# Cross-attention block followed by a top-2 mixture-of-experts feed-forward layer

A Trainium2 kernel in raw Bass, and a series of changes to it. Each change is traced through the code, then its result is given.

The attention part runs 37 steps, and the lags `LAG_B`, `LAG_C` and `LAG_D` let one step work on several batches at different stages. Sync moves data, the tensor engine fills PSUM, the scalar and vector engines drain it, and Pool computes row scales, low halves and the normalised attention output. Shared PSUM tensors such as `ps_p` and `ps_t` are used several times per step, and `uses` turns a step and a use index k into the semaphore count that proves an earlier use done. Three-slot buffers such as `xt`, `cT` and `va` rotate by batch number. The expert part walks eight experts in pairs, with five chunks per expert, and prepares the next expert's weights and slot lists during the current expert's chunks.

## The inputs

The reference program's inputs, by name, type and shape:

~~~text
x: float32 [32, 256, 256]
ctx_1024: float32 [32, 256, 256]
g_xattn: float32 [1]
g_ffn: float32 [1]
L0_xattn_Wq: float32 [256, 256]
L0_xattn_bq: float32 [256]
L0_xattn_Wk: float32 [256, 256]
L0_xattn_bk: float32 [256]
L0_xattn_Wv: float32 [256, 256]
L0_xattn_bv: float32 [256]
L0_xattn_Wo: float32 [256, 256]
L0_xattn_bo: float32 [256]
L0_ffn_router_w: float32 [8, 256]
L0_ffn_wg: float32 [8, 256, 1024]
L0_ffn_wu: float32 [8, 256, 1024]
L0_ffn_wd: float32 [8, 1024, 256]
~~~

## The kernel

This version passes the check below. Parts that the changes do not touch are left out, as marked.

~~~python
from contextlib import ExitStack
import concourse.bass as bass
from concourse import mybir
P = 128
F32 = mybir.dt.float32
F16 = mybir.dt.float16
I32 = mybir.dt.int32
U32 = mybir.dt.uint32
ALU = mybir.AluOpType
ACT = mybir.ActivationFunctionType
AX_X = mybir.AxisListType.X
B, S, D = 32, 256, 256
H, HD = 16, 16
N = B * S
E, F = 8, 1024
K = 2
CAP = int(1.25 * N / E)
T = N // P
TC = S // P
KC = D // P
HM = H // KC
FC = F // P
EPS = 1e-5
QK_SCALE = 16.0
M_SCALE = QK_SCALE * QK_SCALE
SM_SCALE = 1.0 / HD ** 0.5
KROWS = 96
MROW = KROWS
ROW = D + E
SPARE = P
SLOTS = CAP // P
KEPT = 100.0
PRO, TRIPS, NBUF = 6, 8, 3
LAG_B, LAG_C, LAG_D = 1, 2, 4
STEPS = B + LAG_D + 1
T_USES = (0, 0, LAG_D)
P_USES = (0, 0, LAG_D, LAG_B)
M_USES = (LAG_B + 1, LAG_D + 1, LAG_B)
def due(n):
    return not isinstance(n, int) or n > 0
def active(i, lag):
    return not isinstance(i, int) or 0 <= i - lag < B
def uses(i, lags, k):
    if isinstance(i, int):
        return sum(min(max(i - lag, 0), B) for lag in lags) + sum(active(i, lag) for lag in lags[:k])
    return i * len(lags) + (k - sum(lags))
def run(eng, step):
    for i in range(PRO):
        step(i, i % NBUF, i // NBUF)
    with eng.Fori(0, TRIPS) as trip:
        for r in range(NBUF):
            step(trip * NBUF + (PRO + r), r, trip + PRO // NBUF)
    for i in range(PRO + TRIPS * NBUF, STEPS):
        step(i, i % NBUF, i // NBUF)
def lagged(r, turn, lag):
    q = (r - lag) // NBUF
    return (r - lag) % NBUF, turn + q
def wide(ap, n):
    return ap.unsqueeze(1).to_broadcast([ap.shape[0], n, ap.shape[1]])
def attention(nc, dram, wsel, ident, raw):
    x, ctx, out, rows, rsum, rinv = (dram[k] for k in ("x", "ctx", "out", "rows", "rsum", "rinv"))
    NPT = 4
    with ExitStack() as es:
        def sb(name, shape, dt=F32):
            return es.enter_context(nc.sbuf_tensor(name, shape, dt))
        def pb(name):
            return es.enter_context(nc.psum_tensor(name, [P, 512], F32))
        def sem(name):
            return es.enter_context(nc.semaphore(name))
# ... lines 70 to 205 left out
        N_CONST = 16 * (3 + H + 1 + 2 * KC + 3)
        POOL_CONSTS = 6
        FIXED = 5
        DVE_CONSTS = 6
        def token_rows(t, b, width):
            return t[bass.ts(b, TC), :, 0:width].rearrange("c p n -> p c n")
        block = es.enter_context(nc.Block())
        def alone(eng):
            eng.sem_inc(waited, 1)
        @block.sync
        def _(sp):
            for dst, src in ((wq_raw, dram["wq"]), (wk_raw, dram["wk"]), (wv_sb, dram["wv"])):
                sp.dma_start(dst[:], src.rearrange("(c p) n -> p c n", p=P)).then_inc(const_in, 16)
            for s in range(H):
                c, g, j = s // 8, (s // 4) % 2, s % 4
                p0 = 32 * j + HD * g
                sp.dma_start(wo_sb[p0:p0 + HD, c, :], dram["wo"][s * HD:(s + 1) * HD, :]).then_inc(const_in, 16)
            sp.dma_start(rt_rows[:], dram["router"]).then_inc(const_in, 16)
            with nc.allow_non_contiguous_dma(reason="256 bias values onto partitions, once"):
                for dst, src in ((bq_raw, dram["bq"]), (bk_raw, dram["bk"])):
                    for a in range(KC):
                        sp.dma_start(dst[:, a:a + 1], src[a * P:(a + 1) * P].rearrange("(m d) -> d m", m=HM)
                                     .unsqueeze(2)).then_inc(const_in, 16)
            for dst, src in ((bv_sb, dram["bv"]), (bo_sb, dram["bo"]), (g_raw, dram["g_xattn"])):
                sp.dma_start(dst[:], src.partition_broadcast(P)).then_inc(const_in, 16)
            sp.dma_start(xt[:, 0, :, :], token_rows(x, 0, D)).then_inc(x_in[0], 16)
            sp.dma_start(ct[:, 0, :, :], token_rows(ctx, 0, D)).then_inc(c_in[0], 16)
            def step(i, r, turn):
                if active(i, -1):
                    if due(i - 1):
                        sp.wait_ge(z_done, i - 1)
                    alone(sp)
                    sp.dma_start(xt[:, (r + 1) % NBUF, :, :], token_rows(x, i + 1, D)).then_inc(x_in[(r + 1) % NBUF], 16)
                    if due(i - 1):
                        sp.wait_ge(t_mm, uses(i - 2, T_USES, 1) + 1)
                    alone(sp)
                    sp.dma_start(ct[:, (r + 1) % NBUF, :, :], token_rows(ctx, i + 1, D)).then_inc(c_in[(r + 1) % NBUF], 16)
                if active(i, LAG_C + 1):
                    b = i - LAG_C - 1
                    rr, _ = lagged(r, turn, LAG_C + 1)
                    sp.wait_ge(u_done, 2 * b + 2)
                    for g in range(2):
                        sp.dma_start(rsum.rearrange("(j a c q) -> a j c q", j=4, a=2, c=KC)[g],
                                     u[HD:P:32, g:4:2, :]).then_inc(den_out, 16)
                    if due(b - 2):
                        sp.wait_ge(an_done, b - 2)
                    for g in range(2):
                        for j in range(4):
                            p0 = 32 * j + HD * g
                            sp.dma_start(uc[p0:p0 + HD, rr, :, :], u[32 * j:32 * j + HD, g:4:2, :]).then_inc(uc_in, 16)
                    sp.wait_ge(den_out, 32 * (b + 1))
                    if due(b):
# ... lines 258 to 260 left out
                if active(i, LAG_B + 1):
                    b = i - LAG_B - 1
                    rr, _ = lagged(r, turn, LAG_B + 1)
                    sp.wait_ge(m_out, uses(i, M_USES, 0) + 1)
                    alone(sp)
                    sp.dma_start(qa[rr][MROW:MROW + 1, :, 1, :], mrow[:, 1, :]).then_inc(m_stack[1], 16)
# ... lines 267 to 308 left out
                if active(i, LAG_C + 1):
# ... lines 310 to 319 left out
                    sp.dma_start(rb[:, rr, :, :], rinv.rearrange("(j n) -> j n", j=8).unsqueeze(1)
                                 .to_broadcast([8, HD, KC * S])).then_inc(rb_in, 16)
            run(sp, step)
            for n in range(PREP):
# ... lines 324 to 328 left out
        def _(pool):
# ... lines 330 to 336 left out
            nc.gpsimd.memset(mhalf[:], -0.5).then_inc(const_pool, 1)
            nc.gpsimd.memset(va[:, :, :, :, HD:2 * HD], 1.0).then_inc(const_pool, 1)
            pool.wait_ge(const_pool, POOL_CONSTS)
            pool.wait_ge(const_dve, DVE_CONSTS)
            def row_scales(b):
                pool.wait_ge(mv1_done, b + 1)
                if due(b):
                    pool.wait_ge(z_done, b)
                nc.gpsimd.tensor_tensor(ve1[:], mv1[:, :, 1], eps_sb[:], ALU.add).then_inc(ve1_done, 1)
                pool.wait_ge(ve1_done, b + 1)
                nc.gpsimd.tensor_tensor(rs1[:], ve1[:], mhalf[:], ALU.pow).then_inc(rs1_done, 1)
            row_scales(0)
            def fixed_rows(n):
                pool.wait_ge(rs1_done, n + 1)
                count = 0
                for t, row0, row1, value in ((qa[n], 32, 64, 0.0), (ka[n], 32, 64, 0.0), (qa[n], 64, 96, 0.0),
                                             (ka[n], 64, 96, 0.0), (ka[n], MROW, MROW + 1, -M_SCALE)):
                    if count:
                        pool.wait_ge(fixed[n], count)
                    if value:
                        nc.gpsimd.memset(t[row0:row1, :, :, :], value).then_inc(fixed[n], 1)
                    else:
                        nc.gpsimd.memset(t[row0:row1, :, :, :].bitcast(F32), 0.0).then_inc(fixed[n], 1)
                    count += 1
                pool.wait_ge(fixed[n], count)
            def step(i, r, turn):
                if isinstance(i, int) and i < NBUF:
                    fixed_rows(i)
                if active(i, LAG_D):
                    b = i - LAG_D
                    rr, _ = lagged(r, turn, LAG_D)
                    pool.wait_ge(uc_in, 128 * (b + 1))
                    pool.wait_ge(rb_in, 16 * (b + 1))
                    if due(b):
                        pool.wait_ge(p_mm, uses(i - 1, P_USES, 2) + 1)
                    nc.gpsimd.tensor_tensor(an[:], uc[:, rr, :, :], rb[:, rr, :, :], ALU.mult).then_inc(an_done, 1)
                    pool.wait_ge(xr_in, 16 * (b + 1))
                    if due(b):
                        pool.wait_ge(x1_done, b)
                    nc.gpsimd.tensor_tensor(xb[:], xr[:], wide(bo_g[:], TC), ALU.add).then_inc(xb_done, 1)
                if active(i, 0):
                    pool.wait_ge(qh_done, i + 1)
                    if due(i):
                        pool.wait_ge(q_stack, 48 * i)
                    nc.gpsimd.tensor_tensor(ql[:], q32[:], qh[:], ALU.subtract).then_inc(ql_done, 1)
                    pool.wait_ge(kh_done, i + 1)
                    if due(i):
                        pool.wait_ge(k_stack, 48 * i)
                    nc.gpsimd.tensor_tensor(kl[:], k32[:], kh[:], ALU.subtract).then_inc(kl_done, 1)
                if active(i, LAG_D):
                    b = i - LAG_D
                    pool.wait_ge(mv2_done, b + 1)
                    if due(b):
                        pool.wait_ge(z2_done, b)
                    nc.gpsimd.tensor_tensor(ve2[:], mv2[:, :, 1], eps_sb[:], ALU.add).then_inc(ve2_done, 1)
                    pool.wait_ge(ve2_done, b + 1)
                    nc.gpsimd.tensor_tensor(rs2[:], ve2[:], mhalf[:], ALU.pow).then_inc(rs2_done, 1)
                if active(i, -1):
                    row_scales(i + 1)
            run(pool, step)
        @block.tensor
        def _(pe):
            pe.wait_ge(const_pool, POOL_CONSTS)
            pe.wait_ge(const_in, N_CONST)
            for c in range(KC):
# ... lines 402 to 404 left out
            def transposes(src):
                for kc in range(KC):
                    for c in range(TC):
                        last = nc.tensor.transpose(ps_t[:, kc * S + c * P:kc * S + (c + 1) * P],
                                                   src[:, c, kc * P:(kc + 1) * P], ident[:])
                return last
            def step(i, r, turn):
# ... lines 412 to 414 left out
                def free(out_sem, lags, k):
                    n = uses(i, lags, k)
                    if due(n):
                        pe.wait_ge(out_sem, n)
                def scores(s):
                    if s == 0:
                        pe.wait_ge(q_stack, 48 * (bB + 1))
                        pe.wait_ge(k_stack, 48 * (bB + 1))
                    n = H * bB + s - 1
                    if due(n):
# ... lines 425 to 454 left out
                def max_rows(k, half, b):
                    free(m_out, M_USES, k)
                    pe.wait_ge(mx_done, H * b + HM * (half + 1))
                    for c in range(TC):
                        last = nc.tensor.transpose(ps_m[0:HM, c * P:(c + 1) * P],
                                                   mx[:, c, half * HM:(half + 1) * HM], ident[:])
                    last.then_inc(m_mm, 1)
                for s in range(H + 2):
# ... lines 463 to 466 left out
                    if s == 0 and active(i, 0):
                        pe.wait_ge(z_done, i + 1)
                        free(t_out, T_USES, 0)
                        transposes(z).then_inc(t_mm, 1)
                    if s == 2 and active(i, LAG_B + 1):
                        max_rows(0, 1, bB - 1)
                    if s == 2 and active(i, 0):
                        pe.wait_ge(t_out, uses(i, T_USES, 0) + 1)
                        free(p_out, P_USES, 0)
                        for m in range(KC):
                            for c in range(KC):
                                last = nc.tensor.matmul(ps_p[:, m * S:(m + 1) * S], wq_sb[:, c, m * P:(m + 1) * P], zT[:, c, :],
                                                        start=(c == 0), stop=(c == KC - 1))
                        last.then_inc(p_mm, 1)
                    if s == 2 and active(i, 0):
                        pe.wait_ge(c_in[r], 16 * (turn + 1))
                        free(t_out, T_USES, 1)
                        transposes(ct[:, r]).then_inc(t_mm, 1)
                    if s == 5 and active(i, 0):
                        pe.wait_ge(t_out, uses(i, T_USES, 1) + 1)
                        free(p_out, P_USES, 1)
                        for m in range(KC):
                            for c in range(KC):
                                last = nc.tensor.matmul(ps_p[:, m * S:(m + 1) * S], wk_sb[:, c, m * P:(m + 1) * P], cT[:, r, c, :],
                                                        start=(c == 0), stop=(c == KC - 1))
                        last.then_inc(p_mm, 1)
                    if s == 9 and active(i, LAG_D):
                        pe.wait_ge(an_done, bD + 1)
                        free(p_out, P_USES, 2)
                        for c in range(TC):
                            for kc in range(KC):
                                last = nc.tensor.matmul(ps_p[:, c * D:(c + 1) * D], an[:, kc, c * P:(c + 1) * P],
                                                        wo_sb[:, kc, :], start=(kc == 0), stop=(kc == KC - 1))
                        last.then_inc(p_mm, 1)
                    if s == 10 and active(i, LAG_B):
                        max_rows(2, 0, bB)
                    if s == 14 and active(i, LAG_B):
                        free(p_out, P_USES, 3)
                        for c in range(TC):
                            for kc in range(KC):
                                last = nc.tensor.matmul(ps_p[:, c * D:(c + 1) * D], cT[:, rB, kc, c * P:(c + 1) * P],
                                                        wv_sb[:, kc, :], start=(kc == 0), stop=(kc == KC - 1))
                        last.then_inc(p_mm, 1)
                    if s == 15 and active(i, LAG_D):
                        pe.wait_ge(z2_done, bD + 1)
                        free(t_out, T_USES, 2)
                        transposes(zr).then_inc(t_mm, 1)
                    if s == 4 and active(i, LAG_D + 1):
                        pe.wait_ge(t_out, uses(i - 1, T_USES, 2) + 1)
                        free(m_out, M_USES, 1)
                        for c in range(TC):
# ... lines 518 to 525 left out
        def _(act):
# ... lines 527 to 529 left out
            def step(i, r, turn):
                bB, bC, bD = i - LAG_B, i - LAG_C, i - LAG_D
                def max_out(k, half, b):
                    act.wait_ge(m_mm, uses(i, M_USES, k) + 1)
                    if due(b):
                        act.wait_ge(m_stack[half], 16 * b)
                    nc.scalar.activation(mrow[:, half, :], ps_m[0:HM, 0:S], ACT.Copy,
                                         scale=1.0 / M_SCALE).then_inc(m_out, 1)
                def biased(k, dst, bias, reused):
                    act.wait_ge(p_mm, uses(i, P_USES, k) + 1)
                    if due(i):
                        act.wait_ge(reused, i)
                    for m in range(KC):
                        last = nc.scalar.activation(dst[:, m, :], ps_p[:, m * S:(m + 1) * S], ACT.Identity,
                                                    bias=bias[:, m:m + 1], scale=QK_SCALE)
                    last.then_inc(p_out, 1)
                for s in range(H + 2):
                    if s < H and active(i, LAG_C):
                        act.wait_ge(k_sc, H * bC + s + 1)
                        n = H * bC + s + 1 - NPT
                        if due(n):
                            act.wait_ge(pv_done, n)
                        nc.scalar.activation(pT[:, s % NPT, :, :], ps_k[s % 2][:].rearrange("p (c q) -> p c q", c=TC),
                                             ACT.Exp, scale=SM_SCALE / M_SCALE).then_inc(p_done, 1)
                    if s == 0 and active(i, 0):
                        act.wait_ge(t_mm, uses(i, T_USES, 0) + 1)
                        if due(i):
                            act.wait_ge(p_mm, uses(i - 1, P_USES, 0) + 1)
                        nc.scalar.copy(zT[:], ps_t[:].rearrange("p (c q) -> p c q", c=KC)).then_inc(t_out, 1)
                    if s == 2 and active(i, LAG_B + 1):
                        max_out(0, 1, bB - 1)
                    if s == 3 and active(i, 0):
                        act.wait_ge(t_mm, uses(i, T_USES, 1) + 1)
                        if due(i - 2):
                            act.wait_ge(p_mm, uses(i - 2, P_USES, 3) + 1)
                        nc.scalar.copy(cT[:, r, :, :], ps_t[:].rearrange("p (c q) -> p c q", c=KC)).then_inc(t_out, 1)
                    if s == 3 and active(i, 0):
                        biased(0, q32, bq_sb, ql_done)
                    if s == 6 and active(i, 0):
                        biased(1, k32, bk_sb, kl_done)
                    if s == 11 and active(i, LAG_B):
                        max_out(2, 0, bB)
                    if s in (9, 17) and active(i, LAG_C):
                        half = 0 if s == 9 else 1
                        act.wait_ge(pv_done, H * bC + HM * (half + 1))
                        if half == 0 and due(bC):
                            act.wait_ge(uc_in, 128 * bC)
                            act.wait_ge(den_out, 32 * bC)
                        nc.scalar.copy(u[:, 2 * half:2 * half + 2, :],
                                       ps_v[:].rearrange("p (g q) -> p g q", g=2)).then_inc(u_done, 1)
                    if s == 16 and active(i, LAG_D):
                        act.wait_ge(t_mm, uses(i, T_USES, 2) + 1)
                        if due(bD):
                            act.wait_ge(m_mm, uses(i, M_USES, 1) + 1)
                        nc.scalar.copy(z2T[:], ps_t[:].rearrange("p (c q) -> p c q", c=KC)).then_inc(t_out, 1)
                    if s == 6 and active(i, LAG_D + 1):
                        b = bD - 1
                        act.wait_ge(ntop_done, b + 1)
                        if due(b):
                            act.wait_ge(w2_done, b)
                        for c in range(TC):
                            last = nc.scalar.activation(ex[:, c, :], top[:, c, :], ACT.Exp,
# ... lines 592 to 595 left out
        def _(dve):
# ... lines 597 to 611 left out
            def row_moments(b, r, turn):
                dve.wait_ge(x_in[r], 16 * (turn + 1))
                for c in range(TC):
                    last = nc.vector.bn_stats(st1[:, c, :], xt[:, r, c, :])
                last.then_inc(st1_done, 1)
                dve.wait_ge(st1_done, b + 1)
                alone(dve)
                for c in range(TC):
                    last = nc.vector.bn_aggr(mv1[:, c, :], st1[:, c, :])
                last.then_inc(mv1_done, 1)
            def normed(b, r):
                dve.wait_ge(rs1_done, b + 1)
                if due(b):
                    dve.wait_ge(t_mm, uses(b - 1, T_USES, 0) + 1)
                for c in range(TC):
                    last = nc.vector.tensor_scalar(z[:, c, :], xt[:, r, c, :], mv1[:, c, 0:1], rs1[:, c:c + 1],
                                                   ALU.subtract, ALU.mult)
                last.then_inc(z_done, 1)
            row_moments(0, 0, 0)
            normed(0, 0)
            def step(i, r, turn):
# ... lines 633 to 656 left out
                def weights(b):
                    dve.wait_ge(ex_done, b + 1)
                    nc.vector.scalar_tensor_tensor(out=dn0[:], in0=esum[:], scalar=1e-6, in1=ex[:, :, 1],
                                                   op0=ALU.mult, op1=ALU.add).then_inc(dn0_done, 1)
                    dve.wait_ge(dn0_done, b + 1)
                    nc.vector.tensor_scalar(dn[:], dn0[:], 1.0, None, ALU.add).then_inc(dn_done, 1)
                    dve.wait_ge(dn_done, b + 1)
                    nc.vector.reciprocal(w12[:, :, 0], dn[:]).then_inc(w1_done, 1)
                    dve.wait_ge(w1_done, b + 1)
                    nc.vector.tensor_tensor(w12[:, :, 1], ex[:, :, 1], w12[:, :, 0], ALU.mult).then_inc(w2_done, 1)
                    dve.wait_ge(oh_done, b + 1)
                    nc.vector.tensor_tensor(hit[:], oh[:, 0], oh[:, 1], ALU.add).then_inc(hit_done, 1)
                    dve.wait_ge(w2_done, b + 1)
                    for k in range(K):
                        last = nc.vector.tensor_tensor(ow[:, k, :, :], oh[:, k, :, :],
                                                       w12[:, :, k:k + 1].to_broadcast([P, TC, E]), ALU.mult)
                    last.then_inc(ow_done, 1)
                    dve.wait_ge(ow_done, b + 1)
                    nc.vector.tensor_tensor(zr[:, :, D:ROW], ow[:, 0], ow[:, 1], ALU.add).then_inc(wt_done, 1)
                    dve.wait_ge(wt_done, b + 1)
                    dve.wait_ge(hit_done, b + 1)
                    nc.vector.scalar_tensor_tensor(out=wsel[:, :, bass.ts(b, TC)].rearrange("p e t -> p t e"),
                                                   in0=hit[:], scalar=-1.0, in1=zr[:, :, D:ROW],
                                                   op0=ALU.add, op1=ALU.add).then_inc(wsel_done, 1)
                for s in range(H):
                    if active(i, LAG_B):
                        dve.wait_ge(s_mm, H * bB + s + 1)
                        if s == 0 and due(bB):
                            dve.wait_ge(m_mm, uses(i - 1, M_USES, 2) + 1)
                        if s == HM and due(bB):
                            dve.wait_ge(m_mm, uses(i, M_USES, 0) + 1)
                        nc.vector.tensor_reduce(mx[:, :, s], ps_s[s % 2][:].rearrange("p (c k) -> p c k", c=TC),
                                                AX_X, ALU.max).then_inc(mx_done, 1)
                    if s == 5 and active(i, LAG_D + 1):
                        logits_top(bD - 1)
                    if s == 4 and active(i, 0):
                        dve.wait_ge(p_out, uses(i, P_USES, 0) + 1)
                        if due(i):
                            dve.wait_ge(q_stack, 48 * i)
                        nc.vector.tensor_copy(qh[:], q32[:]).then_inc(qh_done, 1)
                    if s == 7 and active(i, LAG_D + 1):
                        weights(bD - 1)
                    if s == 8 and active(i, 0):
                        dve.wait_ge(p_out, uses(i, P_USES, 1) + 1)
                        if due(i):
                            dve.wait_ge(k_stack, 48 * i)
                        nc.vector.tensor_copy(kh[:], k32[:]).then_inc(kh_done, 1)
                    if s == 9 and active(i, LAG_C + 1):
                        b = i - LAG_C - 1
                        dve.wait_ge(den_in, 16 * (b + 1))
                        if due(b):
                            dve.wait_ge(rec_out, 16 * b)
                        nc.vector.reciprocal(rec[:], den[:]).then_inc(rec_done, 1)
                    if s == 10 and active(i, LAG_D):
                        dve.wait_ge(p_mm, uses(i, P_USES, 2) + 1)
                        dve.wait_ge(xb_done, bD + 1)
                        if due(bD):
                            dve.wait_ge(x1_out, 16 * bD)
                        nc.vector.scalar_tensor_tensor(out=x1[:], in0=ps_p[:].rearrange("p (c n) -> p c n", c=TC),
                                                       scalar=g_tanh[:, 0:1], in1=xb[:], op0=ALU.mult,
                                                       op1=ALU.add).then_inc(p_out, 1)
                    if s == 11 and active(i, LAG_D):
                        dve.wait_ge(p_out, uses(i, P_USES, 2) + 1)
                        for c in range(TC):
                            last = nc.vector.bn_stats(st2[:, c, :], x1[:, c, :])
                        last.then_inc(x1_done, 1)
                        dve.wait_ge(x1_done, bD + 1)
                        alone(dve)
                        for c in range(TC):
                            last = nc.vector.bn_aggr(mv2[:, c, :], st2[:, c, :])
                        last.then_inc(mv2_done, 1)
                    if s == 12 and active(i, -1):
                        row_moments(i + 1, (r + 1) % NBUF, turn + (r + 1) // NBUF)
                    if s == 14 and active(i, -1):
                        normed(i + 1, (r + 1) % NBUF)
                    if s == 13 and active(i, LAG_D):
                        dve.wait_ge(rs2_done, bD + 1)
                        if due(bD):
                            dve.wait_ge(rows_out, 16 * bD)
                        for c in range(TC):
                            last = nc.vector.tensor_scalar(zr[:, c, 0:D], x1[:, c, :], mv2[:, c, 0:1], rs2[:, c:c + 1],
                                                           ALU.subtract, ALU.mult)
                        last.then_inc(z2_done, 1)
                    if s == 15 and active(i, LAG_B):
                        dve.wait_ge(p_mm, uses(i, P_USES, 3) + 1)
                        if due(bB - 2):
                            dve.wait_ge(pv_done, H * (bB - 2))
                        nc.vector.tensor_tensor(va[:, rB, :, :, 0:HD],
                                                ps_p[:].rearrange("p (c h d) -> p c h d", c=TC, h=H),
                                                bv_sb[:].rearrange("p (h d) -> p h d", h=H).unsqueeze(1)
                                                .to_broadcast([P, TC, H, HD]), ALU.add).then_inc(p_out, 1)
            run(dve, step)
Z_SCALE = 16.0
W_SCALE = 64.0
H_SCALE = 16.0
CH = 2
CHUNKS = SLOTS // CH
CS = CH * P
PAIRS = FC // 2
GW = KC * F
WCOLS = 2 * GW + FC * D
PREP = 3
OH = 8
OHG = T // OH
def weight_pieces(n):
    return slice(n * (WCOLS // PREP), (n + 1) * (WCOLS // PREP))
# ... lines 763 to 765 left out
def experts(nc, dram, wsel, ident, raw):
    out_rows, rows = dram["out_rows"], dram["rows_flat"]
    BITS = range(29, -1, -1)
    with ExitStack() as es:
        def sb(name, shape, dt=F32):
            return es.enter_context(nc.sbuf_tensor(name, shape, dt))
        def pb(name):
            return es.enter_context(nc.psum_tensor(name, [P, 512], F32))
        def sem(name):
            return es.enter_context(nc.semaphore(name))
# ... lines 776 to 880 left out
        CONSTS = 19
        def alone(eng):
            eng.sem_inc(waited, 1)
        def all_pairs(eng, pair):
            pair(0)
            with eng.Fori(1, E // 2 - 1) as j:
                pair(j)
            pair(E // 2 - 1)
        def later(e):
            return not isinstance(e, int) or e + 1 < E
        block = es.enter_context(nc.Block())
        @block.sync
        def _(sp):
            wflat = dram["wflat"]
            sp.dma_start(wflat.rearrange("(e p t) -> p e t", e=E, p=P), wsel[:]).then_inc(w_out, 16)
            sp.dma_start(g_raw[:], dram["g_ffn"].partition_broadcast(P)).then_inc(g_in, 16)
            sp.wait_ge(w_out, 16)
            sp.dma_start(wall[:], wflat.rearrange("(q n) -> q n", q=P)).then_inc(w_in, 16)
            sp.wait_ge(cp, CONSTS)
            sp.dma_start(out_rows[N:N + SPARE, :], zero[:]).then_inc(zero_out, 16)
            def pair(j):
                for ep in range(2):
                    e = j * 2 + ep
                    for n in range(PREP):
                        if later(e):
                            sp.wait_ge(wh_done, PREP * e + n + 1)
                            alone(sp)
                            sp.wait_ge(wl_done, PREP * e + n + 1)
                            alone(sp)
                            load_weights(sp, dram, raw, e + 1, n, raw_in[n])
            all_pairs(sp, pair)
# ... lines 912 to 1084 left out
        def _(act):
            act.wait_ge(g_in, 16)
            nc.scalar.activation(g_tanh[:], g_raw[:], ACT.Tanh).then_inc(g_t, 1)
            def split_high(e, ep, n):
                if due(e):
                    act.wait_ge(raw_in[n], 16 * e)
                if n == 0 and due(e - 1):
                    act.wait_ge(y_mm, CHUNKS * (e - 1))
                nc.scalar.activation(wh[ep][:, weight_pieces(n)], raw[:, weight_pieces(n)], ACT.Copy,
                                     scale=W_SCALE).then_inc(wh_done, 1)
            def tokens_high(nn, par):
                act.wait_ge(z_mm, nn + 1)
                if due(nn - 1):
                    act.wait_ge(gu_mm, PAIRS * (nn - 1))
                nc.scalar.activation(zh[par][:], ps_z[:].rearrange("p (c q) -> p c q", c=KC), ACT.Copy,
                                     scale=Z_SCALE).then_inc(zh_done, 1)
            for n in range(PREP):
                split_high(0, 0, n)
            tokens_high(0, 0)
            def hidden_high(nn, par, m):
                act.wait_ge(hs_done, PAIRS * nn + m + 1)
                if m == 0 and due(nn - 1):
                    act.wait_ge(y_mm, nn - 1)
                nc.scalar.copy(hh[par][:, 2 * m:2 * m + 2, :], hs[m % 2][:]).then_inc(hh_done, 1)
            def pair(j):
                for k in range(2 * CHUNKS):
                    ep, q, par = k // CHUNKS, k % CHUNKS, k % 2
                    nn, e = j * (2 * CHUNKS) + k, j * 2 + ep
                    for m in range(PAIRS):
                        act.wait_ge(gu_mm, PAIRS * nn + m + 1)
                        n = PAIRS * nn + m - 1
                        if due(n):
                            act.wait_ge(hs_done, n)
                        nc.scalar.activation(sg[m % 2][:], ps_g[m % 2][:].rearrange("p (c q) -> p c q", c=2), ACT.Silu,
                                             scale=1.0 / (Z_SCALE * W_SCALE)).then_inc(sg_done, 1)
                        if m:
                            hidden_high(nn, par, m - 1)
                        if m == PAIRS - 1:
                            hidden_high(nn, par, m)
                        if m == 1 and (q < CHUNKS - 1 or later(e)):
                            tokens_high(nn + 1, 1 - par)
                        if m == 2 and q < PREP and later(e):
                            split_high(e + 1, 1 - ep, q)
            all_pairs(act, pair)
        @block.vector
        def _(dve):
            dve.wait_ge(cp, CONSTS)
            dve.wait_ge(g_t, 1)
            nc.vector.tensor_scalar(g_out[:], g_tanh[:], 1.0 / (H_SCALE * W_SCALE), None, ALU.mult).then_inc(g_t, 1)
            def split_low(e, ep, n, width=None, part_=0):
                dve.wait_ge(wh_done, PREP * e + n + 1)
                cols = weight_pieces(n)
                nc.vector.scalar_tensor_tensor(out=wl[ep][:, cols], in0=raw[:, cols], scalar=W_SCALE, in1=wh[ep][:, cols],
                                               op0=ALU.mult, op1=ALU.subtract).then_inc(wl_done, 1)
# ... lines 1139 to 1191 left out
            def slot_rhs(e, ep):
                if due(e):
                    dve.wait_ge(hot_used, OHG * e)
                nc.vector.tensor_copy(pe_x[:], pin[:, bass.ds(e, 1), :].rearrange("p a t -> p (a t)"))
                nc.vector.tensor_copy(je_x[:], jin[:, bass.ds(e, 1), :].rearrange("p a t -> p (a t)")).then_inc(rhs_step, 1)
                dve.wait_ge(rhs_step, 2 * e + 1)
                nc.vector.tensor_tensor(hits[:], je_x[:].unsqueeze(2).to_broadcast([P, T, SLOTS]),
                                        slot_j[:].unsqueeze(1).to_broadcast([P, T, SLOTS]), ALU.is_equal).then_inc(rhs_step, 1)
                dve.wait_ge(rhs_step, 2 * e + 2)
                nc.vector.tensor_tensor(rhs[ep][:, :, 0:SLOTS], hits[:], tok_t[:].unsqueeze(2).to_broadcast([P, T, SLOTS]),
                                        ALU.mult)
                nc.vector.tensor_scalar(rhs[ep][:, :, SLOTS:], hits[:], part[:, 0:1], None, ALU.mult).then_inc(rhs_done, 1)
            def hot_group(e, g):
                n = OHG * e + g - 1
                if due(n):
                    dve.wait_ge(hot_used, n)
                nc.vector.tensor_tensor(hot[g % 2][:], slot_p[:].unsqueeze(1).to_broadcast([P, OH, P]),
                                        pe_x[:, g * OH:(g + 1) * OH].unsqueeze(2).to_broadcast([P, OH, P]),
                                        ALU.is_equal).then_inc(hot_done, 1)
            def slot_indices(e, ep):
                dve.wait_ge(lst_mm, e + 1)
                nc.vector.tensor_copy(lst[:], ps_i[:, 0:2 * SLOTS]).then_inc(list_step, 1)
                dve.wait_ge(list_step, 3 * e + 1)
                nc.vector.scalar_tensor_tensor(out=tok[:], in0=lst[:, 0:SLOTS], scalar=float(P), in1=lst[:, SLOTS:],
                                               op0=ALU.mult, op1=ALU.add).then_inc(list_step, 1)
                nc.vector.tensor_scalar(unused[:], lst[:, 0:SLOTS], 0.0, spare[:, 0:1], ALU.is_equal,
                                        ALU.mult).then_inc(list_step, 1)
                dve.wait_ge(list_step, 3 * e + 3)
                if due(e - 1):
                    dve.wait_ge(added, 32 * CHUNKS * (e - 1))
                nc.vector.tensor_scalar(gidx[ep][:], tok[:], -float(P), 0.0, ALU.add, ALU.max)
                nc.vector.scalar_tensor_tensor(out=sidx[ep][:], in0=tok[:], scalar=-float(P), in1=unused[:], op0=ALU.add,
                                               op1=ALU.add).then_inc(idx_done, 1)
            slot_rhs(0, 0)
            dve.wait_ge(rhs_done, 1)
            for g in range(OHG):
                hot_group(0, g)
            slot_indices(0, 0)
            def tokens_low(nn, par):
                dve.wait_ge(zh_done, nn + 1)
                nc.vector.scalar_tensor_tensor(out=zl[par][:], in0=ps_z[:].rearrange("p (c q) -> p c q", c=KC),
                                               scalar=Z_SCALE, in1=zh[par][:], op0=ALU.mult,
                                               op1=ALU.subtract).then_inc(zl_done, 1)
            def slot_weights(nn, par, e):
                if due(nn - 1):
                    dve.wait_ge(y_done, nn - 1)
                nc.vector.tensor_scalar(wsc[par][:], got[par][:, :, bass.ds(e + D, 1)], g_out[:, 0:1], None,
                                        ALU.mult).then_inc(wsc_done, 1)
            tokens_low(0, 0)
            slot_weights(0, 0, 0)
            def hidden_low(nn, par, m):
                dve.wait_ge(hh_done, PAIRS * nn + m + 1)
                nc.vector.tensor_tensor(hl[par][:, 2 * m:2 * m + 2, :], hs[m % 2][:], hh[par][:, 2 * m:2 * m + 2, :],
                                        ALU.subtract).then_inc(hl_done, 1)
            def weigh(nn, par):
                dve.wait_ge(y_mm, nn + 1)
                if due(nn - 1):
                    dve.wait_ge(added, 32 * (nn - 1))
                for c in range(CH):
                    last = nc.vector.tensor_scalar(y[par][:, c, :], ps_y[par][:, c * D:(c + 1) * D], wsc[par][:, c, :],
                                                   None, ALU.mult)
                last.then_inc(y_done, 1)
            def pair(j):
                for k in range(2 * CHUNKS):
                    ep, q, par = k // CHUNKS, k % CHUNKS, k % 2
                    nn, e = j * (2 * CHUNKS) + k, j * 2 + ep
                    for m in range(PAIRS):
# ... lines 1259 to 1261 left out
                            dve.wait_ge(hl_done, n - 2)
                        nc.vector.scalar_tensor_tensor(out=hs[m % 2][:], in0=ps_u[m % 2][:].rearrange("p (c q) -> p c q", c=2),
                                                       scalar=H_SCALE / (Z_SCALE * W_SCALE), in1=sg[m % 2][:],
                                                       op0=ALU.mult, op1=ALU.mult).then_inc(hs_done, 1)
                        if m:
                            hidden_low(nn, par, m - 1)
                        if m == 1 and (q < CHUNKS - 1 or later(e)):
                            tokens_low(nn + 1, 1 - par)
                        if m == 2 and due(nn):
                            weigh(nn - 1, 1 - par)
                        if m == 2 and (q < CHUNKS - 1 or later(e)):
                            slot_weights(nn + 1, 1 - par, e if q < CHUNKS - 1 else e + 1)
                        if q < OHG // 2 and later(e):
                            if m == 0 and q == 0:
                                slot_rhs(e + 1, 1 - ep)
                            if m == 0:
                                hot_group(e + 1, 2 * q)
                            if m == 1:
                                hot_group(e + 1, 2 * q + 1)
                        if m == 3 and q < PREP and later(e):
                            split_low(e + 1, 1 - ep, q)
                        if m == PAIRS - 1:
                            hidden_low(nn, par, m)
                            if q == OHG // 2 - 1 and later(e):
                                slot_indices(e + 1, 1 - ep)
            all_pairs(dve, pair)
            weigh(E * CHUNKS - 1, 1)
def block_program(nc, x, ctx, g_xattn, g_ffn, wq, bq, wk, bk, wv, bv, wo, bo, router, wg, wu, wd, out):
    dram = {
        "x": x.rearrange("b (c p) n -> (b c) p n", p=P), "ctx": ctx.rearrange("b (c p) n -> (b c) p n", p=P),
        "wq": wq, "bq": bq, "wk": wk, "bk": bk, "wv": wv, "bv": bv, "wo": wo, "bo": bo,
        "g_xattn": g_xattn, "g_ffn": g_ffn, "router": router, "wg": wg, "wu": wu, "wd": wd,
        "out": out.rearrange("(t p) n -> t p n", p=P), "out_rows": out,
    }
    dram["rows_flat"] = nc.dram_tensor("rows", [N, ROW], F32).ap()
    dram["rows"] = dram["rows_flat"].rearrange("(t p) n -> t p n", p=P)
    dram["rsum"] = nc.dram_tensor("rsum", [H * S], F32).ap()
    dram["rinv"] = nc.dram_tensor("rinv", [H * S], F32).ap()
    dram["wflat"] = nc.dram_tensor("wflat", [E * P * T], F32).ap()
    with ExitStack() as es:
        wsel = es.enter_context(nc.sbuf_tensor("wsel", [P, E, T], F32))
        ident = es.enter_context(nc.sbuf_tensor("ident", [P, P], F32))
        raw = es.enter_context(nc.sbuf_tensor("raw", [P, WCOLS], F32))
        attention(nc, dram, wsel, ident, raw)
        experts(nc, dram, wsel, ident, raw)
_INS = ["x", "ctx_1024", "g_xattn", "g_ffn", "L0_xattn_Wq", "L0_xattn_bq", "L0_xattn_Wk", "L0_xattn_bk",
        "L0_xattn_Wv", "L0_xattn_bv", "L0_xattn_Wo", "L0_xattn_bo", "L0_ffn_router_w", "L0_ffn_wg",
        "L0_ffn_wu", "L0_ffn_wd"]
def kernel(**inputs):
# ... lines 1311 to 1315 left out
    for name in _INS:
        a = np.ascontiguousarray(inputs[name])
        arrays[f"in_{name}"] = a
        args.append(nc.dram_tensor(f"in_{name}", a.shape, mybir.dt.from_np(a.dtype), kind="ExternalInput").ap())
    args.append(nc.dram_tensor("out_rows", (N + SPARE, D), F32, kind="ExternalOutput").ap())
# ... lines 1321 to 1324 left out
~~~

## The check

Each version is built for the chip and then run in the instruction-level simulator with its race detector on. The run must end, and the outputs must be finite and agree with the reference within bounds. A version can fail by a data race (a PSUM bank conflict among them), a semaphore race, a deadlock, NaN or inf, wrong values, a read of memory that it has not written, or a refusal by the build. The simulator fills memory that was never written with NaN and refuses most reads of bytes that still belong to an earlier tile.

## Change 1, to the kernel above

~~~diff
--- before.py
+++ after.py
@@ -500,7 +500,7 @@
                         last.then_inc(p_mm, 1)
                     if s == 10 and active(i, LAG_B):
                         max_rows(2, 0, bB)
-                    if s == 14 and active(i, LAG_B):
+                    if s == 16 and active(i, LAG_B):
                         free(p_out, P_USES, 3)
                         for c in range(TC):
                             for kc in range(KC):
@@ -701,7 +701,7 @@
                         if due(i):
                             dve.wait_ge(k_stack, 48 * i)
                         nc.vector.tensor_copy(kh[:], k32[:]).then_inc(kh_done, 1)
-                    if s == 9 and active(i, LAG_C + 1):
+                    if s == 12 and active(i, LAG_C + 1):
                         b = i - LAG_C - 1
                         dve.wait_ge(den_in, 16 * (b + 1))
                         if due(b):
@@ -715,7 +715,6 @@
                         nc.vector.scalar_tensor_tensor(out=x1[:], in0=ps_p[:].rearrange("p (c n) -> p c n", c=TC),
                                                        scalar=g_tanh[:, 0:1], in1=xb[:], op0=ALU.mult,
                                                        op1=ALU.add).then_inc(p_out, 1)
-                    if s == 11 and active(i, LAG_D):
                         dve.wait_ge(p_out, uses(i, P_USES, 2) + 1)
                         for c in range(TC):
                             last = nc.vector.bn_stats(st2[:, c, :], x1[:, c, :])
@@ -725,7 +724,7 @@
                         for c in range(TC):
                             last = nc.vector.bn_aggr(mv2[:, c, :], st2[:, c, :])
                         last.then_inc(mv2_done, 1)
-                    if s == 12 and active(i, -1):
+                    if s == 11 and active(i, -1):
                         row_moments(i + 1, (r + 1) % NBUF, turn + (r + 1) // NBUF)
                     if s == 14 and active(i, -1):
                         normed(i + 1, (r + 1) % NBUF)
@@ -1119,12 +1118,12 @@
                                              scale=1.0 / (Z_SCALE * W_SCALE)).then_inc(sg_done, 1)
                         if m:
                             hidden_high(nn, par, m - 1)
+                        if m == 1 and q < PREP and later(e):
+                            split_high(e + 1, 1 - ep, q)
                         if m == PAIRS - 1:
                             hidden_high(nn, par, m)
-                        if m == 1 and (q < CHUNKS - 1 or later(e)):
-                            tokens_high(nn + 1, 1 - par)
-                        if m == 2 and q < PREP and later(e):
-                            split_high(e + 1, 1 - ep, q)
+                            if q < CHUNKS - 1 or later(e):
+                                tokens_high(nn + 1, 1 - par)
             all_pairs(act, pair)
         @block.vector
         def _(dve):
@@ -1227,18 +1226,14 @@
             for g in range(OHG):
                 hot_group(0, g)
             slot_indices(0, 0)
-            def tokens_low(nn, par):
+            def tokens_low(nn, par, e):
                 dve.wait_ge(zh_done, nn + 1)
                 nc.vector.scalar_tensor_tensor(out=zl[par][:], in0=ps_z[:].rearrange("p (c q) -> p c q", c=KC),
                                                scalar=Z_SCALE, in1=zh[par][:], op0=ALU.mult,
                                                op1=ALU.subtract).then_inc(zl_done, 1)
-            def slot_weights(nn, par, e):
-                if due(nn - 1):
-                    dve.wait_ge(y_done, nn - 1)
                 nc.vector.tensor_scalar(wsc[par][:], got[par][:, :, bass.ds(e + D, 1)], g_out[:, 0:1], None,
                                         ALU.mult).then_inc(wsc_done, 1)
-            tokens_low(0, 0)
-            slot_weights(0, 0, 0)
+            tokens_low(0, 0, 0)
             def hidden_low(nn, par, m):
                 dve.wait_ge(hh_done, PAIRS * nn + m + 1)
                 nc.vector.tensor_tensor(hl[par][:, 2 * m:2 * m + 2, :], hs[m % 2][:], hh[par][:, 2 * m:2 * m + 2, :],
@@ -1265,25 +1260,24 @@
                                                        op0=ALU.mult, op1=ALU.mult).then_inc(hs_done, 1)
                         if m:
                             hidden_low(nn, par, m - 1)
-                        if m == 1 and (q < CHUNKS - 1 or later(e)):
-                            tokens_low(nn + 1, 1 - par)
-                        if m == 2 and due(nn):
+                        if m == 1 and due(nn):
                             weigh(nn - 1, 1 - par)
-                        if m == 2 and (q < CHUNKS - 1 or later(e)):
-                            slot_weights(nn + 1, 1 - par, e if q < CHUNKS - 1 else e + 1)
-                        if q < OHG // 2 and later(e):
+                        if q < PREP and later(e):
                             if m == 0 and q == 0:
                                 slot_rhs(e + 1, 1 - ep)
                             if m == 0:
                                 hot_group(e + 1, 2 * q)
-                            if m == 1:
+                            if m == 2:
                                 hot_group(e + 1, 2 * q + 1)
-                        if m == 3 and q < PREP and later(e):
-                            split_low(e + 1, 1 - ep, q)
+                                split_low(e + 1, 1 - ep, q)
                         if m == PAIRS - 1:
                             hidden_low(nn, par, m)
-                            if q == OHG // 2 - 1 and later(e):
+                            if q < CHUNKS - 1:
+                                tokens_low(nn + 1, 1 - par, e)
+                            if q == PREP - 1 and later(e):
                                 slot_indices(e + 1, 1 - ep)
+                            if q == CHUNKS - 1 and later(e):
+                                tokens_low(nn + 1, 1 - par, e + 1)
             all_pairs(dve, pair)
             weigh(E * CHUNKS - 1, 1)
 def block_program(nc, x, ctx, g_xattn, g_ffn, wq, bq, wk, bk, wv, bv, wo, bo, router, wg, wu, wd, out):
~~~

This change shifts several attention steps to other values of `s`, moves `split_high`, `tokens_high`, `weigh`, `hot_group` and `split_low` within the expert loop, and folds `slot_weights` into `tokens_low`. Two things are to be checked: whether every overwrite of `wsc[par]` follows its last read without the `y_done` wait, and whether all `OHG` groups of `hot_group` are issued for each expert before `slot_indices` waits on `lst_mm`.

`weigh(nn - 1, 1 - par)` reads `wsc[1 - par]` at `m == 1`, and `tokens_low` rewrites it at `m == PAIRS - 1`, which is 3. Between them the vector queue holds `hidden_low(nn, par, m)` with m = 3, which waits for `hh_done` at 4 * nn + 4. The scalar engine raises that only after the same count of `hs_done`, from a vector instruction queued behind `weigh`. The Trainium skill (PSUM — Partial Sum Buffer) calls this queue strict FIFO, so the read is over and `wsc` is safe.

`OHG = T // OH` is 64 / 8 = 8, and `dve.wait_ge(hot_used, OHG * e)` counts eight groups per expert. Expert 0 gets all eight before the loop. For expert 1 the calls stand under `q < PREP`: q = 0, 1, 2 issue groups 0 to 5. No line issues groups 6 and 7.

At q = 2, m = 3, `slot_indices(1, 1)` waits for `lst_mm` at 2, the list summed over all eight groups. The tensor engine waits for the seventh `hot_done` of expert 1, which only the vector queue can raise, and that queue is parked on `lst_mm`. Both stop.

Verdict: it deadlocks.

Result: the version deadlocked.

~~~text
DeadlockException: Deadlock detected!
simulate(): machine quiescent with 45 timeline(s) still parked — deadlock:
  core 0 I-12824: parked on SemWait { wait: SyncWait { sync_type: semaphore, id: 212, ant_name: Some("hs_done"), wait_mode: sem_ge_imm, wait_value: Some(13), wait_reg: None }, receive_overhead_ns: 4 }
  core 0 I-14070: parked on SemWait { wait: SyncWait { sync_type: semaphore, id: 197, ant_name: Some("lst_mm"), wait_mode: sem_ge_imm, wait_value: Some(2), wait_reg: None }, receive_overhead_ns: 7 }
  core 0 I-14072: parked on DeviceAcquire { device: Engine { engine: DVE, component: WAIT_STAGE }, role: OTHER, parts: DeviceParts { mask: 65535, mode: 0 } }
  core 0 I-14073: parked on DeviceAcquire { device: Engine { engine: DVE, component: WAIT_STAGE }, role: OTHER, parts: DeviceParts { mask: 65535, mode: 0 } }
[cut]
~~~

## Change 2, to the kernel above

~~~diff
--- before.py
+++ after.py
@@ -228,14 +228,16 @@
                                      .unsqueeze(2)).then_inc(const_in, 16)
             for dst, src in ((bv_sb, dram["bv"]), (bo_sb, dram["bo"]), (g_raw, dram["g_xattn"])):
                 sp.dma_start(dst[:], src.partition_broadcast(P)).then_inc(const_in, 16)
-            sp.dma_start(xt[:, 0, :, :], token_rows(x, 0, D)).then_inc(x_in[0], 16)
+            for n in range(2):
+                sp.dma_start(xt[:, n, :, :], token_rows(x, n, D)).then_inc(x_in[n], 16)
             sp.dma_start(ct[:, 0, :, :], token_rows(ctx, 0, D)).then_inc(c_in[0], 16)
             def step(i, r, turn):
+                if active(i, -2):
+                    if due(i):
+                        sp.wait_ge(z_done, i)
+                    alone(sp)
+                    sp.dma_start(xt[:, (r + 2) % NBUF, :, :], token_rows(x, i + 2, D)).then_inc(x_in[(r + 2) % NBUF], 16)
                 if active(i, -1):
-                    if due(i - 1):
-                        sp.wait_ge(z_done, i - 1)
-                    alone(sp)
-                    sp.dma_start(xt[:, (r + 1) % NBUF, :, :], token_rows(x, i + 1, D)).then_inc(x_in[(r + 1) % NBUF], 16)
                     if due(i - 1):
                         sp.wait_ge(t_mm, uses(i - 2, T_USES, 1) + 1)
                     alone(sp)
@@ -347,7 +349,7 @@
                 nc.gpsimd.tensor_tensor(rs1[:], ve1[:], mhalf[:], ALU.pow).then_inc(rs1_done, 1)
             row_scales(0)
             def fixed_rows(n):
-                pool.wait_ge(rs1_done, n + 1)
+                pool.wait_ge(rs1_done, n + 2)
                 count = 0
                 for t, row0, row1, value in ((qa[n], 32, 64, 0.0), (ka[n], 32, 64, 0.0), (qa[n], 64, 96, 0.0),
                                              (ka[n], 64, 96, 0.0), (ka[n], MROW, MROW + 1, -M_SCALE)):
@@ -360,6 +362,8 @@
                     count += 1
                 pool.wait_ge(fixed[n], count)
             def step(i, r, turn):
+                if active(i, -1):
+                    row_scales(i + 1)
                 if isinstance(i, int) and i < NBUF:
                     fixed_rows(i)
                 if active(i, LAG_D):
@@ -391,8 +395,6 @@
                     nc.gpsimd.tensor_tensor(ve2[:], mv2[:, :, 1], eps_sb[:], ALU.add).then_inc(ve2_done, 1)
                     pool.wait_ge(ve2_done, b + 1)
                     nc.gpsimd.tensor_tensor(rs2[:], ve2[:], mhalf[:], ALU.pow).then_inc(rs2_done, 1)
-                if active(i, -1):
-                    row_scales(i + 1)
             run(pool, step)
         @block.tensor
         def _(pe):
@@ -482,7 +484,7 @@
                         pe.wait_ge(c_in[r], 16 * (turn + 1))
                         free(t_out, T_USES, 1)
                         transposes(ct[:, r]).then_inc(t_mm, 1)
-                    if s == 5 and active(i, 0):
+                    if s == 6 and active(i, 0):
                         pe.wait_ge(t_out, uses(i, T_USES, 1) + 1)
                         free(p_out, P_USES, 1)
                         for m in range(KC):
@@ -565,7 +567,7 @@
                         nc.scalar.copy(cT[:, r, :, :], ps_t[:].rearrange("p (c q) -> p c q", c=KC)).then_inc(t_out, 1)
                     if s == 3 and active(i, 0):
                         biased(0, q32, bq_sb, ql_done)
-                    if s == 6 and active(i, 0):
+                    if s == 7 and active(i, 0):
                         biased(1, k32, bk_sb, kl_done)
                     if s == 11 and active(i, LAG_B):
                         max_out(2, 0, bB)
@@ -725,9 +727,9 @@
                         for c in range(TC):
                             last = nc.vector.bn_aggr(mv2[:, c, :], st2[:, c, :])
                         last.then_inc(mv2_done, 1)
-                    if s == 12 and active(i, -1):
+                    if s == 1 and active(i, -1):
                         row_moments(i + 1, (r + 1) % NBUF, turn + (r + 1) // NBUF)
-                    if s == 14 and active(i, -1):
+                    if s == 3 and active(i, -1):
                         normed(i + 1, (r + 1) % NBUF)
                     if s == 13 and active(i, LAG_D):
                         dve.wait_ge(rs2_done, bD + 1)
~~~

This change loads `xt` two batches ahead, runs `row_moments`, `normed` and `row_scales` earlier in each step, and issues the K projection and its bias one `s` later. Two things are to be checked: whether `z_done` at `i` proves slot `(r + 2) % NBUF` of `xt` is no longer read, and whether the waits among `row_scales`, `row_moments` and `normed` form no cycle.

Batch b lives in slot b % 3 of `xt`, so the load of batch i + 2 replaces batch i - 1. The printed readers are `bn_stats` in `row_moments` and `tensor_scalar` in `normed`, both on the vector engine, and the last instruction of `normed(b)` brings `z_done` to b + 1. `sp.wait_ge(z_done, i)` therefore covers `normed(i - 1)` and the `row_moments(i - 1)` before it. At i = 0 no wait is due and slot 2 is empty. Each load adds 16 to its slot's `x_in`, matching `16 * (turn + 1)`.

In step i `row_moments(i + 1)` at `s == 1` needs the load at the top of sync's step i - 1. Pool opens step i with `row_scales(i + 1)`, which waits for that `mv1_done` and for `z_done` at i + 1, raised in step i - 1. `normed(i + 1)` at `s == 3` then gets `rs1_done` at i + 2. Pool waits for `qh_done`, raised at `s == 4`, only after `row_scales`, so the chain runs one way. `fixed_rows(n)` waits for n + 2, the count the `row_scales` just before it raises.

Verdict: it passes the check.

Result: the version passed the check.

## Change 3, to the kernel above

~~~diff
--- before.py
+++ after.py
@@ -500,7 +500,7 @@
                         last.then_inc(p_mm, 1)
                     if s == 10 and active(i, LAG_B):
                         max_rows(2, 0, bB)
-                    if s == 14 and active(i, LAG_B):
+                    if s == 16 and active(i, LAG_B):
                         free(p_out, P_USES, 3)
                         for c in range(TC):
                             for kc in range(KC):
@@ -701,7 +701,7 @@
                         if due(i):
                             dve.wait_ge(k_stack, 48 * i)
                         nc.vector.tensor_copy(kh[:], k32[:]).then_inc(kh_done, 1)
-                    if s == 9 and active(i, LAG_C + 1):
+                    if s == 12 and active(i, LAG_C + 1):
                         b = i - LAG_C - 1
                         dve.wait_ge(den_in, 16 * (b + 1))
                         if due(b):
@@ -715,7 +715,6 @@
                         nc.vector.scalar_tensor_tensor(out=x1[:], in0=ps_p[:].rearrange("p (c n) -> p c n", c=TC),
                                                        scalar=g_tanh[:, 0:1], in1=xb[:], op0=ALU.mult,
                                                        op1=ALU.add).then_inc(p_out, 1)
-                    if s == 11 and active(i, LAG_D):
                         dve.wait_ge(p_out, uses(i, P_USES, 2) + 1)
                         for c in range(TC):
                             last = nc.vector.bn_stats(st2[:, c, :], x1[:, c, :])
@@ -725,7 +724,7 @@
                         for c in range(TC):
                             last = nc.vector.bn_aggr(mv2[:, c, :], st2[:, c, :])
                         last.then_inc(mv2_done, 1)
-                    if s == 12 and active(i, -1):
+                    if s == 11 and active(i, -1):
                         row_moments(i + 1, (r + 1) % NBUF, turn + (r + 1) // NBUF)
                     if s == 14 and active(i, -1):
                         normed(i + 1, (r + 1) % NBUF)
~~~

This change issues the V projection at `s == 16`, the reciprocal into `rec` at `s == 12`, the `st2` statistics directly after `x1`, and `row_moments` at `s == 11`. Two things are to be checked: whether `p_mm` and `p_out` still count the four uses of `ps_p` in one order on every engine, and whether the `den_in` and `rec_done` waits close no cycle with the sync queue.

The tensor engine issues its `ps_p` groups at `s == 2`, `s == 5`, `s == 9` and `s == 16`, so k still rises 0, 1, 2, 3. At i = 10 `free(p_out, P_USES, k)` waits for 35, 36, 37 and 38. The drains follow the same order: `biased` on the scalar engine at 3 and 6, then `x1` at 10 and `va` at 15 on the vector engine. On its way to 16 the tensor engine needs `z2_done` from vector `s == 13` and `p_out` at 38 from `x1`, both ahead of the `va` add. The statistics wait for that same 38. The counts hold.

For batch b = i - 3 sync starts from `u_done` at 2b + 2, reached by the scalar engine in step i - 1. The reciprocal returns through `rinv` to the `rb` load that closes sync's step. Ahead of it now stand `x1`, which needs `an` of batch i - 4 and so the `rb` load of step i - 1, and `row_moments`, whose `x_in` load tops sync's step i. Neither needs batch i - 3's reciprocal, which `an` reads in step i + 1, so no circle forms.

Verdict: it passes the check.

Result: the version passed the check.

## Change 4, to the kernel above

~~~diff
--- before.py
+++ after.py
@@ -347,7 +347,7 @@
                 nc.gpsimd.tensor_tensor(rs1[:], ve1[:], mhalf[:], ALU.pow).then_inc(rs1_done, 1)
             row_scales(0)
             def fixed_rows(n):
-                pool.wait_ge(rs1_done, n + 1)
+                pool.wait_ge(rs1_done, n + 2)
                 count = 0
                 for t, row0, row1, value in ((qa[n], 32, 64, 0.0), (ka[n], 32, 64, 0.0), (qa[n], 64, 96, 0.0),
                                              (ka[n], 64, 96, 0.0), (ka[n], MROW, MROW + 1, -M_SCALE)):
@@ -360,6 +360,8 @@
                     count += 1
                 pool.wait_ge(fixed[n], count)
             def step(i, r, turn):
+                if active(i, -1):
+                    row_scales(i + 1)
                 if isinstance(i, int) and i < NBUF:
                     fixed_rows(i)
                 if active(i, LAG_D):
@@ -391,8 +393,6 @@
                     nc.gpsimd.tensor_tensor(ve2[:], mv2[:, :, 1], eps_sb[:], ALU.add).then_inc(ve2_done, 1)
                     pool.wait_ge(ve2_done, b + 1)
                     nc.gpsimd.tensor_tensor(rs2[:], ve2[:], mhalf[:], ALU.pow).then_inc(rs2_done, 1)
-                if active(i, -1):
-                    row_scales(i + 1)
             run(pool, step)
         @block.tensor
         def _(pe):
@@ -482,7 +482,7 @@
                         pe.wait_ge(c_in[r], 16 * (turn + 1))
                         free(t_out, T_USES, 1)
                         transposes(ct[:, r]).then_inc(t_mm, 1)
-                    if s == 5 and active(i, 0):
+                    if s == 6 and active(i, 0):
                         pe.wait_ge(t_out, uses(i, T_USES, 1) + 1)
                         free(p_out, P_USES, 1)
                         for m in range(KC):
@@ -565,7 +565,7 @@
                         nc.scalar.copy(cT[:, r, :, :], ps_t[:].rearrange("p (c q) -> p c q", c=KC)).then_inc(t_out, 1)
                     if s == 3 and active(i, 0):
                         biased(0, q32, bq_sb, ql_done)
-                    if s == 6 and active(i, 0):
+                    if s == 7 and active(i, 0):
                         biased(1, k32, bk_sb, kl_done)
                     if s == 11 and active(i, LAG_B):
                         max_out(2, 0, bB)
@@ -725,9 +725,9 @@
                         for c in range(TC):
                             last = nc.vector.bn_aggr(mv2[:, c, :], st2[:, c, :])
                         last.then_inc(mv2_done, 1)
-                    if s == 12 and active(i, -1):
+                    if s == 1 and active(i, -1):
                         row_moments(i + 1, (r + 1) % NBUF, turn + (r + 1) // NBUF)
-                    if s == 14 and active(i, -1):
+                    if s == 3 and active(i, -1):
                         normed(i + 1, (r + 1) % NBUF)
                     if s == 13 and active(i, LAG_D):
                         dve.wait_ge(rs2_done, bD + 1)
~~~

This change runs `row_moments`, `normed` and `row_scales` near the start of each step, keeps the one-batch-ahead load of `xt`, and issues the K projection and its bias one `s` later. Two things are to be checked: whether the sync queue can issue the `x_in` load before anything needs `row_moments` at `s == 1`, and whether `normed` rewrites `z` only after `transposes(z)` has read it.

The load into `xt[:, (r + 1) % NBUF, :, :]` is the first transfer of sync's step i. Its `sp.wait_ge(z_done, i - 1)` counts `normed(i - 2)`, the last reader of that slot, issued in vector step i - 3. In sync's step i - 1 the printed waits ahead of it include `u_done`, completed at scalar `s == 17` of step i - 2, and `m_out`, raised at scalar `s == 2` of step i - 1. Neither stands behind `row_moments(i + 1)`, so the load is issued and `x_in` is met.

`normed(i + 1)` at `s == 3` waits for `t_mm` at `uses(i, T_USES, 0) + 1`. At i = 5 that is 11 + 1 = 12: eight transposes from steps 0 to 3, three from step 4, then `transposes(z)` of step 5 at tensor `s == 0`. That transpose needs `z_done` at i + 1, from step i - 1, so `z` is rewritten only after it is read.

`normed` also needs `rs1_done` at i + 2. Pool's step opens with `row_scales(i + 1)`, ahead of its wait for `qh_done`, whose copy follows `normed` at `s == 4`. The order is consistent on all engines.

Verdict: it passes the check.

Result: the version passed the check.

## Change 5, on top of change 2

~~~diff
--- before.py
+++ after.py
@@ -349,7 +349,7 @@
                 nc.gpsimd.tensor_tensor(rs1[:], ve1[:], mhalf[:], ALU.pow).then_inc(rs1_done, 1)
             row_scales(0)
             def fixed_rows(n):
-                pool.wait_ge(rs1_done, n + 2)
+                pool.wait_ge(rs1_done, n + 1)
                 count = 0
                 for t, row0, row1, value in ((qa[n], 32, 64, 0.0), (ka[n], 32, 64, 0.0), (qa[n], 64, 96, 0.0),
                                              (ka[n], 64, 96, 0.0), (ka[n], MROW, MROW + 1, -M_SCALE)):
~~~

This change lowers the `rs1_done` count that `fixed_rows` awaits from `n + 2` to `n + 1`, while `row_scales(i + 1)` still precedes it in the step. Two things are to be checked: whether the memsets of `qa[n]` and `ka[n]` are independent of a `rs1` write possibly still in flight, and whether the next `row_scales` is otherwise ordered after the reads and writes of `ve1` and `rs1`.

In step n Pool runs `row_scales(n + 1)` and then `fixed_rows(n)`. At n = 0 `row_scales(1)` has waited for `z_done` at 1, so `normed(0)` has run and `rs1_done` already stood at 1; the new wait passes at once. The instruction in front is the `ALU.pow` into `rs1[:]` over 128 partitions, whose completion brings the count to 2. Behind it comes the memset of `qa[0]` rows 32 to 63. The bytes differ, the partitions do not.

The Trainium skill (GPSIMD Engine Reference) gives each Q7 core a 16-partition share of an instruction and lets a core start the next one while others still write. In the `pow` core 2 writes partitions 32 to 47. The `memset` starts at partition 32; with its shares counted from there, partitions 32 to 47 are its first share and fall to another core, which may be done with its own `pow` share while core 2 still writes. No wait orders the two writes: a race.

The next `row_scales` waits for `z_done`, hence for a `normed` that itself waited for this `pow`. `ve1` and `rs1` are safe; the first memset is not.

Verdict: it fails with a data race.

Result: the version failed with a data race.

~~~text
RaceCondition: Serialization hazard (Pool instruction with Q7 core 2 writing SBUF partitions 32-47 then Pool instruction with Q7 core 0 writing SBUF partitions 32-47): the earlier instruction is Pool instruction #15 and engine Pool is only synchronized with Pool instructions through #14 when the current instruction issues; two Q7 cores both reading, or both writing, the same 16 SBUF partitions at the same time can corrupt data and hang the Pool engine (seen on trn2 hardware). Make the Pool engine wait for the earlier instruction's completion before it issues the current one.
Earlier instruction:
I-901 :  PL TensorTensor wait:S[ve1_done]>=2 out=[dt.float32@rs1_set:[[2, 128], [1, 2]]] in=[dt.float32@ve1_set:[[2, 128], [1, 2]], dt.float32@mhalf_set:[[2, 128], [1, 2]]] op=AluOpType.pow  update:S[rs1_done]++1
Current instruction:
[cut]
~~~

## Change 6, on top of change 3

~~~diff
--- before.py
+++ after.py
@@ -490,7 +490,7 @@
                                 last = nc.tensor.matmul(ps_p[:, m * S:(m + 1) * S], wk_sb[:, c, m * P:(m + 1) * P], cT[:, r, c, :],
                                                         start=(c == 0), stop=(c == KC - 1))
                         last.then_inc(p_mm, 1)
-                    if s == 9 and active(i, LAG_D):
+                    if s == 8 and active(i, LAG_D):
                         pe.wait_ge(an_done, bD + 1)
                         free(p_out, P_USES, 2)
                         for c in range(TC):
@@ -500,14 +500,14 @@
                         last.then_inc(p_mm, 1)
                     if s == 10 and active(i, LAG_B):
                         max_rows(2, 0, bB)
-                    if s == 16 and active(i, LAG_B):
+                    if s == 12 and active(i, LAG_B):
                         free(p_out, P_USES, 3)
                         for c in range(TC):
                             for kc in range(KC):
                                 last = nc.tensor.matmul(ps_p[:, c * D:(c + 1) * D], cT[:, rB, kc, c * P:(c + 1) * P],
                                                         wv_sb[:, kc, :], start=(kc == 0), stop=(kc == KC - 1))
                         last.then_inc(p_mm, 1)
-                    if s == 15 and active(i, LAG_D):
+                    if s == 14 and active(i, LAG_D):
                         pe.wait_ge(z2_done, bD + 1)
                         free(t_out, T_USES, 2)
                         transposes(zr).then_inc(t_mm, 1)
@@ -577,12 +577,12 @@
                             act.wait_ge(den_out, 32 * bC)
                         nc.scalar.copy(u[:, 2 * half:2 * half + 2, :],
                                        ps_v[:].rearrange("p (g q) -> p g q", g=2)).then_inc(u_done, 1)
-                    if s == 16 and active(i, LAG_D):
+                    if s == 15 and active(i, LAG_D):
                         act.wait_ge(t_mm, uses(i, T_USES, 2) + 1)
                         if due(bD):
                             act.wait_ge(m_mm, uses(i, M_USES, 1) + 1)
                         nc.scalar.copy(z2T[:], ps_t[:].rearrange("p (c q) -> p c q", c=KC)).then_inc(t_out, 1)
-                    if s == 6 and active(i, LAG_D + 1):
+                    if s == 7 and active(i, LAG_D + 1):
                         b = bD - 1
                         act.wait_ge(ntop_done, b + 1)
                         if due(b):
@@ -694,9 +694,9 @@
                         if due(i):
                             dve.wait_ge(q_stack, 48 * i)
                         nc.vector.tensor_copy(qh[:], q32[:]).then_inc(qh_done, 1)
-                    if s == 7 and active(i, LAG_D + 1):
+                    if s == 8 and active(i, LAG_D + 1):
                         weights(bD - 1)
-                    if s == 8 and active(i, 0):
+                    if s == 7 and active(i, 0):
                         dve.wait_ge(p_out, uses(i, P_USES, 1) + 1)
                         if due(i):
                             dve.wait_ge(k_stack, 48 * i)
@@ -707,7 +707,15 @@
                         if due(b):
                             dve.wait_ge(rec_out, 16 * b)
                         nc.vector.reciprocal(rec[:], den[:]).then_inc(rec_done, 1)
-                    if s == 10 and active(i, LAG_D):
+                    if s == 14 and active(i, LAG_B):
+                        dve.wait_ge(p_mm, uses(i, P_USES, 3) + 1)
+                        if due(bB - 2):
+                            dve.wait_ge(pv_done, H * (bB - 2))
+                        nc.vector.tensor_tensor(va[:, rB, :, :, 0:HD],
+                                                ps_p[:].rearrange("p (c h d) -> p c h d", c=TC, h=H),
+                                                bv_sb[:].rearrange("p (h d) -> p h d", h=H).unsqueeze(1)
+                                                .to_broadcast([P, TC, H, HD]), ALU.add).then_inc(p_out, 1)
+                    if s == 9 and active(i, LAG_D):
                         dve.wait_ge(p_mm, uses(i, P_USES, 2) + 1)
                         dve.wait_ge(xb_done, bD + 1)
                         if due(bD):
@@ -724,11 +732,11 @@
                         for c in range(TC):
                             last = nc.vector.bn_aggr(mv2[:, c, :], st2[:, c, :])
                         last.then_inc(mv2_done, 1)
-                    if s == 11 and active(i, -1):
+                    if s == 10 and active(i, -1):
                         row_moments(i + 1, (r + 1) % NBUF, turn + (r + 1) // NBUF)
-                    if s == 14 and active(i, -1):
+                    if s == 13 and active(i, -1):
                         normed(i + 1, (r + 1) % NBUF)
-                    if s == 13 and active(i, LAG_D):
+                    if s == 12 and active(i, LAG_D):
                         dve.wait_ge(rs2_done, bD + 1)
                         if due(bD):
                             dve.wait_ge(rows_out, 16 * bD)
@@ -736,14 +744,6 @@
                             last = nc.vector.tensor_scalar(zr[:, c, 0:D], x1[:, c, :], mv2[:, c, 0:1], rs2[:, c:c + 1],
                                                            ALU.subtract, ALU.mult)
                         last.then_inc(z2_done, 1)
-                    if s == 15 and active(i, LAG_B):
-                        dve.wait_ge(p_mm, uses(i, P_USES, 3) + 1)
-                        if due(bB - 2):
-                            dve.wait_ge(pv_done, H * (bB - 2))
-                        nc.vector.tensor_tensor(va[:, rB, :, :, 0:HD],
-                                                ps_p[:].rearrange("p (c h d) -> p c h d", c=TC, h=H),
-                                                bv_sb[:].rearrange("p (h d) -> p h d", h=H).unsqueeze(1)
-                                                .to_broadcast([P, TC, H, HD]), ALU.add).then_inc(p_out, 1)
             run(dve, step)
 Z_SCALE = 16.0
 W_SCALE = 64.0
~~~

This change reassigns the output and V projections, the `zr` transposes, and their consumers on the scalar and vector engines to other values of `s`, and places the `kh` copy ahead of `weights`. Two things are to be checked: whether each `ps_p` use is drained through `p_out` before the next one overwrites it, and whether the `ex_done`, `z2_done` and `p_mm` waits can all be met in the new order.

The four `ps_p` groups now stand at tensor `s == 2`, `s == 5`, `s == 8` and `s == 12`, still in the order k = 0, 1, 2, 3. Their drains are `biased` at scalar 3 and 6, `x1` at vector 9 and `va` at vector 14. Each group begins with `free(p_out, P_USES, k)`; at i = 10 the counts are 35, 36, 37 and 38, one drain more each time, and the next step's Q projection waits for 39. No group overwrites an undrained one.

`weights` at vector 8 waits for `ex_done`, raised at scalar 7; that activation waits for `ntop_done` from `logits_top` at vector 5. The `kh` copy at vector 7 needs the drain at scalar 6 and `k_stack` at 48 * i, the count that `scores` already awaits at tensor `s == 0`. `x1` at 9 waits for the group at tensor 8, which needs `an_done`, the first product of Pool's step. `zr` at vector 12 needs `rs2_done`, which Pool reaches after `qh` at 4, `kh` at 7 and `mv2_done` at 9. It raises `z2_done` for tensor 14, whose transpose feeds the `z2T` copy at scalar 15. `va` at 14 waits for tensor 12. Each of these waits points to work already ahead in its queue.

Verdict: it passes the check.

Result: the version passed the check.

## Change 7, on top of change 2

~~~diff
--- before.py
+++ after.py
@@ -484,7 +484,7 @@
                         pe.wait_ge(c_in[r], 16 * (turn + 1))
                         free(t_out, T_USES, 1)
                         transposes(ct[:, r]).then_inc(t_mm, 1)
-                    if s == 6 and active(i, 0):
+                    if s == 5 and active(i, 0):
                         pe.wait_ge(t_out, uses(i, T_USES, 1) + 1)
                         free(p_out, P_USES, 1)
                         for m in range(KC):
@@ -567,7 +567,7 @@
                         nc.scalar.copy(cT[:, r, :, :], ps_t[:].rearrange("p (c q) -> p c q", c=KC)).then_inc(t_out, 1)
                     if s == 3 and active(i, 0):
                         biased(0, q32, bq_sb, ql_done)
-                    if s == 7 and active(i, 0):
+                    if s == 6 and active(i, 0):
                         biased(1, k32, bk_sb, kl_done)
                     if s == 11 and active(i, LAG_B):
                         max_out(2, 0, bB)
~~~

This change returns the K projection to `s == 5` on the tensor engine and its `biased` call to `s == 6` on the scalar engine, leaving the earlier `row_moments` and `normed` in place. Two things are to be checked: whether the projection's `t_out` and `p_out` waits can be met by scalar work issued before `s == 6`, and whether `biased` into `k32` still follows the `kl_done` it awaits.

The K projection at tensor `s == 5` waits for `t_out` at `uses(i, T_USES, 1) + 1`, raised by the scalar copy into `cT[:, r, :, :]` at `s == 3`. Its `free(p_out, P_USES, 1)` at i = 10 waits for 36, and the thirty-sixth drain is `biased(0, q32, bq_sb, ql_done)`, also at scalar `s == 3`. These in turn need the tensor work of `s == 2`, the transposes of `ct` and the Q projection, which the queue holds ahead of `s == 5`. The projection then makes `p_mm` 37, the count `biased(1, ...)` awaits at scalar `s == 6`. Both waits are met by earlier scalar work.

`biased` into `k32` still waits for `kl_done` at i. That count comes from Pool's step i - 1, where `kl` reads `k32` of batch i - 1 after waiting for `kh_done` at i, so the vector copy has read it too. Neither needs scalar work of step i: `kh` stands at vector `s == 8` of step i - 1, and `row_scales(i)` ahead of `kl` needs `mv1_done` from `s == 1` there. The new `kh` copy at vector 8 waits for `p_out` at 37, the drain at scalar 6.

Verdict: it passes the check.

Result: the version passed the check.
